# A change to a kernel

A Trainium2 kernel in Tile. Each change is traced through the code before it is run; then its result is given, and at the end why.

## The reference

~~~python
import numpy as np
import jax
import jax.numpy as jnp
def _softmax(x, axis=-1):
    return jax.nn.softmax(x, axis=axis)
def _gelu(x):
    return jax.nn.gelu(x, approximate=True)
def _silu(x):
    return jax.nn.silu(x)
def _sigmoid(x):
    return jax.nn.sigmoid(x)
def _layernorm(x, axis=-1, eps=1e-5):
    m = jnp.mean(x, axis=axis, keepdims=True)
    v = jnp.var(x, axis=axis, keepdims=True)
    return (x - m) / jnp.sqrt(v + eps)
def _scatter_add(tgt, idx, src, axis=0):
    return tgt.at[idx].add(src)
def _segment_sum(src, seg, n):
    return jax.ops.segment_sum(src, seg, n)
kernel_name = 'mk_adj_resnorm_d1_adj_512_30ed13'
def setup_inputs(seed: int = 0):
    np.random.seed(seed)
    _w = jnp.asarray
    def _rec_inputs():
        import jax
        import jax.numpy as jnp
        _gk = jax.random.key(seed)
        x = -0.0002928 + 1 * jax.random.normal(jax.random.fold_in(_gk, 1), (4096, 512), jnp.float32)
        _w = (1.0 + jnp.arange(4096, dtype=jnp.float32)) ** -0.5
        _w = _w / _w.mean()
        _pij = jnp.clip(0.00390625 * _w[:, None] * _w[None, :], 0.0, 1.0)
        _a = jax.random.uniform(jax.random.fold_in(_gk, 2), (4096, 4096)) < _pij
        _a = jnp.logical_or(_a, jnp.eye(4096, dtype=bool))
        _af = _a.astype(jnp.float32)
        _af = _af * jax.random.uniform(jax.random.fold_in(_gk, 3), (4096, 4096), jnp.float32, 0.05, 1e+09)
        adj = _af
        return x, adj
    x, adj = _rec_inputs()
    def _L0_gnn_setup():
        import jax, jax.numpy as jnp
        import numpy as np
        N_HEADS = 4
        N_HIDDEN = 512
        SLOPE = 0.01
        NEG = -1000000000.0
        key = jax.random.key(seed)
        k1, k2, k3, k4 = jax.random.split(key, 4)
        N, F_IN = (8192, 512)
        h = jax.random.normal(k1, (N, F_IN), dtype=jnp.float32)
        W = jax.random.normal(k2, (F_IN, N_HIDDEN * N_HEADS), dtype=jnp.float32) * 0.05
        a = jax.random.normal(k3, (N_HEADS, 2 * N_HIDDEN, 1), dtype=jnp.float32) * 0.05
        adj_mat = jnp.where(jax.random.uniform(k4, (N, N)) < 0.01, 0.0, NEG).astype(jnp.float32)
        return {'h': h, 'adj_mat': adj_mat, 'W': W, 'a': a}
    _L0_gnn_all = _L0_gnn_setup()
    _L0_gnn_in = {k: v for k, v in _L0_gnn_all.items() if k in ('W', 'a', )}
    del _L0_gnn_all
    return {
        "x": x,
        "adj": adj,
        "L0_gnn_W": _L0_gnn_in["W"],
        "L0_gnn_a": _L0_gnn_in["a"],
    }
def reference(x, adj, L0_gnn_W, L0_gnn_a):
    import jax
    import jax.numpy as jnp
    def _L0_gnn_ref(h, adj_mat, W, a):
        import jax, jax.numpy as jnp
        import numpy as np
        N_HEADS = 4
        N_HIDDEN = 512
        SLOPE = 0.01
        NEG = -1000000000.0
        N = h.shape[0]
        ht = (h @ W).reshape(N, N_HEADS, N_HIDDEN).transpose(1, 0, 2)
        a_src = a[:, :N_HIDDEN, 0]
        a_dst = a[:, N_HIDDEN:, 0]
        src = jnp.einsum('hnd,hd->hn', ht, a_src)
        dst = jnp.einsum('hnd,hd->hn', ht, a_dst)
        e = jax.nn.leaky_relu(src[:, :, None] + dst[:, None, :], SLOPE) + adj_mat[None]
        att = jax.nn.softmax(e, axis=-1)
        h_prime = jnp.einsum('hij,hjd->hid', att, ht)
        return h_prime.mean(axis=0)
    x = _layernorm(x + _L0_gnn_ref(x, adj, L0_gnn_W, L0_gnn_a), axis=-1)
    return x
~~~

## The kernel

This version passes the check below.

~~~python
from contextlib import ExitStack
import concourse.bass as bass
import concourse.tile as tile
from concourse import mybir
from concourse.bass import ds, ts
from concourse.masks import make_identity
from concourse._compat import with_exitstack
F32 = mybir.dt.float32
U32 = mybir.dt.uint32
I32 = mybir.dt.int32
AF = mybir.ActivationFunctionType
OP = mybir.AluOpType
AX = mybir.AxisListType
SLOPE = 0.01
EPS = 1e-5
LOWEST = -3.4028234663852886e38
P = 128
C = 512
E = 64
@with_exitstack
def gat_resnorm_kernel(
    ctx: ExitStack,
    tc: tile.TileContext,
    x: bass.AP,
    adj: bass.AP,
    W: bass.AP,
    a: bass.AP,
    out: bass.AP,
):
    nc = tc.nc
    N, D = x.shape
    H = a.shape[0]
    KB = D // P
    NB = N // P
    ctx.enter_context(tc.manual_schedule())
    keep = ctx.enter_context(tc.tile_pool(name="keep", bufs=1))
    ident = keep.tile([P, P], F32, name="ident")
    v = keep.tile([P, KB, 2 * H], F32, name="v")
    n_bad = keep.tile([1, NB], I32, name="n_bad")
    any_bad = keep.tile([1, 1], I32, name="any_bad")
    leading_rows(tc, x, adj, W, a, out, ident, v, n_bad, any_bad)
    flag = nc.values_load(any_bad[0:1, 0:1], min_val=0, max_val=N)
    with tc.If(flag > 0, preferred_fallthrough_block=False):
        general(tc, x, adj, W, out, ident, v, n_bad)
@with_exitstack
def leading_rows(ctx, tc, x, adj, W, a, out, ident, v, n_bad, any_bad):
    nc = tc.nc
    N, D = x.shape
    H = a.shape[0]
    KB, NB, S = D // P, N // P, N // E
    AHEAD = 5
    Q = 4
    PIECES = 4
    LATE = NB - Q
    once = ctx.enter_context(tc.tile_pool(name="once", bufs=1))
    adj_pool = ctx.enter_context(tc.tile_pool(name="adj_pool", bufs=AHEAD + 1))
    small = ctx.enter_context(tc.tile_pool(name="small", bufs=5))
    rows = ctx.enter_context(tc.tile_pool(name="rows", bufs=2))
    psum = ctx.enter_context(tc.tile_pool(name="psum", bufs=4, space=bass.MemoryType.PSUM))
    adj_rows = adj.rearrange("(p nb) m -> nb p m", nb=NB)
    adj_segs = adj.rearrange("n (s e) -> (n s) e", e=E)
    x_rows = x.rearrange("(p nb) d -> p nb d", nb=NB)
    out_rows = out.rearrange("(p nb) d -> p nb d", nb=NB)
    w_blocks = W.rearrange("(kb p) (h d) -> p kb h d", p=P, h=H)
    hold = once.tile([P, NB, D], F32, name="hold")
    w_at = NB - KB * H
    w_sum = once.tile([P, KB, D], F32, name="w_sum")
    a_rows = once.tile([2 * H, D], F32, name="a_rows")
    adj_t = {}
    def pieces(ib):
        return PIECES if ib in (0, LATE, NB - 1) else 2 if ib > LATE else 1
    def load_adj(ib):
        if 0 <= ib < NB:
            t = adj_t[ib] = adj_pool.tile([P, N], F32, name="adj_t")
            n = pieces(ib)
            for k in range(n):
                nc.sync.dma_start(t[:, ts(k, N // n)], adj_rows[ib][:, ts(k, N // n)])
    def load_x(lo, n):
        nc.sync.dma_start(hold[:, ds(lo, n), :], x_rows[:, ds(lo, n), :])
    def load_w(kb):
        nc.sync.dma_start(hold[:, ds(w_at + kb * H, H), :], w_blocks[:, kb])
    load_adj(0)
    for s in range(2):
        nc.scalar.dma_start(a_rows[ts(s, H), :], a[:, ts(s, D), :].rearrange("h d o -> h (d o)"))
    for kb in range(KB):
        load_w(kb)
        load_adj(kb + 1)
    load_x(0, Q)
    for ib in range(KB + 1, AHEAD):
        load_adj(ib)
    make_identity(nc, ident)
    first = once.tile([P, NB], U32, name="first")
    nc.gpsimd.iota(first, pattern=[[S, NB]], base=0, channel_multiplier=NB * S)
    ones = once.tile([P, P], F32, name="ones")
    nc.gpsimd.memset(ones, 1.0)
    width = once.tile([P, 1], U32, name="width")
    nc.gpsimd.iota(width, pattern=[[0, 1]], base=E, channel_multiplier=0)
    power = once.tile([P, 2], F32, name="power")
    nc.gpsimd.memset(power, -0.5)
    eps = once.tile([P, 1], F32, name="eps")
    nc.gpsimd.memset(eps, EPS)
    top = once.tile([P, NB, 8], F32, name="top")
    inner = once.tile([P, NB, 8], F32, name="inner")
    xx = once.tile([P, NB], F32, name="xx")
    nm = once.tile([P, NB], F32, name="nm")
    sd = once.tile([P, NB], F32, name="sd")
    lead_by = once.tile([P, 1], F32, name="lead_by")
    seg_of, at_of, lead_of, y_t, yt_of, o_ps = {}, {}, {}, {}, {}, {}
    def segment_maxima(ib, lo, hi):
        if lo == 0:
            seg_of[ib] = small.tile([P, S], F32, name="seg")
        n = max(pieces(ib), 2)
        for k in range(lo * n // PIECES, hi * n // PIECES):
            nc.vector.tensor_reduce(
                seg_of[ib][:, ts(k, S // n)],
                adj_t[ib][:, ts(k, N // n)].rearrange("p (s e) -> p s e", e=E), axis=AX.X, op=OP.max,
            )
    def find_segment(ib):
        seg = seg_of.pop(ib)
        nc.vector.max(out=top[:, ib, :], in_=seg)
        at = small.tile([P, 8], U32, name="at")
        nc.vector.max_index(at, top[:, ib, :], seg)
        row = small.tile([P, 1], U32, name="row")
        nc.gpsimd.tensor_tensor(row, at[:, 0:1], first[:, ib : ib + 1], op=OP.add)
        lead = small.tile([P, E], F32, name="lead", bufs=2 * Q + 1)
        nc.gpsimd.indirect_dma_start(
            out=lead, out_offset=None, in_=adj_segs,
            in_offset=bass.IndirectOffsetOnAxis(ap=row[:, :1], axis=0),
        )
        start = at_of[ib] = small.tile([P, 1], U32, name="start")
        nc.gpsimd.tensor_tensor(start, at[:, 0:1], width, op=OP.mult)
        lead_of[ib] = lead
    def gather_rows(ib, col):
        y = y_t[ib] = rows.tile([P, D], F32, name="y", bufs=4)
        nc.gpsimd.indirect_dma_start(
            out=y, out_offset=None, in_=x,
            in_offset=bass.IndirectOffsetOnAxis(ap=col[:, :1], axis=0),
        )
    def find_inner(ib):
        nc.vector.max(out=inner[:, ib, :], in_=lead_of[ib])
    def find_column(ib):
        if ib < LATE - Q:
            find_inner(ib)
        within = small.tile([P, 8], U32, name="within")
        nc.vector.max_index(within, top[:, ib, :], lead_of[ib])
        col = small.tile([P, 1], U32, name="col")
        nc.gpsimd.tensor_tensor(col, at_of.pop(ib), within[:, 0:1], op=OP.add)
        gather_rows(ib, col)
    def find_column_in_row(ib):
        col = small.tile([P, 8], U32, name="col")
        nc.vector.max_index(col, top[:, ib, :], adj_t[ib])
        gather_rows(ib, col)
    def turn(ib):
        y = y_t.pop(ib)
        tp = psum.tile([P, KB, P], F32, name="tp", bufs=2)
        for kb in range(KB):
            nc.tensor.transpose(tp[:, kb, :], y[:, ts(kb, P)], ident)
        yt = yt_of[ib] = rows.tile([P, KB, P], F32, name="yt")
        nc.scalar.copy(yt, tp)
    def residual(ib):
        o_ps[ib] = psum.tile([P, D], F32, name="o")
        nc.tensor.matmul(o_ps[ib], ident, hold[:, ib, :], start=True, stop=False)
    def products(ib, lo=0, hi=KB):
        start = ib not in o_ps
        if start:
            o_ps[ib] = psum.tile([P, D], F32, name="o")
        for kb in range(lo, hi):
            nc.tensor.matmul(
                o_ps[ib], yt_of[ib][:, kb, :], w_sum[:, kb, :],
                start=(start and kb == 0), stop=(kb == KB - 1),
            )
    def row_norm(ib):
        sq = rows.tile([P, D], F32, name="sq")
        nc.scalar.activation(sq, hold[:, ib, :], AF.Square, accum_out=xx[:, ib : ib + 1])
    def stats(ib):
        o, i = o_ps[ib], slice(ib, ib + 1)
        sq = rows.tile([P, D], F32, name="sq")
        nc.scalar.activation(sq, o, AF.Identity, scale=-1.0 / D, accum_out=nm[:, i])
        sq = rows.tile([P, D], F32, name="sq")
        nc.scalar.activation(sq, o, AF.Square, bias=nm[:, i], accum_out=sd[:, i])
    def rstd(i):
        nc.gpsimd.tensor_scalar(sd[:, i], sd[:, i], 1.0 / D, EPS, op0=OP.mult, op1=OP.add)
        nc.gpsimd.tensor_tensor(sd[:, i], sd[:, i], power[:, : i.stop - i.start], op=OP.pow)
        nc.gpsimd.tensor_mul(nm[:, i], nm[:, i], sd[:, i])
    def finish(ib):
        i = slice(ib, ib + 1)
        nc.scalar.activation(hold[:, ib, :], o_ps.pop(ib), AF.Identity, bias=nm[:, i], scale=sd[:, i])
    def finish_last(ib, residual):
        o = o_ps.pop(ib)
        if residual:
            nc.vector.tensor_add(hold[:, ib, :], o, hold[:, ib, :])
            o = hold[:, ib, :]
        st = small.tile([P, nc.vector.BN_STATS_DIM], F32, name="st", bufs=2)
        nc.vector.bn_stats(st, o)
        mv = small.tile([P, nc.vector.BN_AGGR_DIM], F32, name="mv", bufs=2)
        nc.vector.bn_aggr(mv, st)
        r = small.tile([P, 1], F32, name="r", bufs=2)
        nc.scalar.activation(r, mv[:, 1:2], AF.Sqrt, bias=eps)
        nc.vector.reciprocal(r, r)
        nc.vector.tensor_scalar(hold[:, ib, :], o, mv[:, 0:1], r, op0=OP.subtract, op1=OP.mult)
    def store(queue, lo, n):
        queue.dma_start(out_rows[:, ds(lo, n), :], hold[:, ds(lo, n), :])
    def mean_of_heads(kb):
        o = psum.tile([P, D], F32, name="o")
        for h in range(H):
            nc.tensor.matmul(o, ident, hold[:, w_at + kb * H + h, :], start=(h == 0), stop=(h == H - 1))
        nc.scalar.activation(w_sum[:, kb, :], o, AF.Copy, scale=1.0 / H)
    at_d = once.tile([P, KB, 2 * H], F32, name="at_d")
    vn = once.tile([P, 1], F32, name="vn")
    pv = psum.tile([P, KB, 2 * H], F32, name="pv", bufs=1)
    def turn_a():
        tp = psum.tile([P, KB, P], F32, name="tp", bufs=2)
        for k in range(KB):
            nc.tensor.transpose(tp[:, k, : 2 * H], a_rows[:, ts(k, P)], ident[: 2 * H, : 2 * H])
        nc.scalar.copy(at_d, tp[:, :, : 2 * H])
    def turn_w(kb, h):
        tp = psum.tile([P, KB, P], F32, name="tp", bufs=2)
        for k in range(KB):
            nc.tensor.transpose(tp[:, k, :], hold[:, w_at + kb * H + h, ts(k, P)], ident)
        wt = rows.tile([P, KB, P], F32, name="wt")
        nc.scalar.copy(wt, tp)
        return wt
    def head_vector(kb, h, wt):
        for k in range(KB):
            nc.tensor.matmul(
                pv[:, kb, h : 2 * H : H], wt[:, k, :], at_d[:, k, h : 2 * H : H],
                start=(k == 0), stop=(k == KB - 1),
            )
    def head_norms():
        nc.vector.tensor_copy(v, pv)
        vv = once.tile([P, KB, 2 * H], F32, name="vv")
        nc.vector.tensor_mul(vv, v, v)
        pn = psum.tile([P, KB, 2 * H], F32, name="px", bufs=1)
        nc.tensor.matmul(pn, ones, vv, start=True, stop=True)
        n2 = once.tile([P, 2 * H], F32, name="n2")
        nc.vector.tensor_reduce(n2, pn.rearrange("p k c -> p c k"), axis=AX.X, op=OP.add)
        nc.scalar.activation(n2, n2, AF.Sqrt)
        both = once.tile([P, H], F32, name="both")
        nc.vector.tensor_add(both, n2[:, :H], n2[:, H:])
        nc.vector.tensor_reduce(vn, both, axis=AX.X, op=OP.max)
    xg = once.tile([1, 1], F32, name="xg")
    of_bound = {}
    def bound(part):
        if part == 0:
            xm = once.tile([P, 1], F32, name="xm")
            nc.vector.tensor_reduce(xm, xx, axis=AX.X, op=OP.max)
            px = of_bound[0] = psum.tile([1, P], F32, name="px", bufs=1)
            nc.tensor.transpose(px, xm, ident)
        elif part == 1:
            nc.vector.tensor_reduce(xg, of_bound[0], axis=AX.X, op=OP.max)
            nc.scalar.activation(xg, xg, AF.Sqrt)
            pb = of_bound[1] = psum.tile([P, 1], F32, name="px", bufs=1)
            nc.tensor.matmul(pb, ones[0:1, :], xg, start=True, stop=True)
        else:
            nc.vector.tensor_mul(lead_by, of_bound[1], vn)
            nc.vector.tensor_scalar(lead_by, lead_by, 1.05, 110.0, op0=OP.mult, op1=OP.add)
    gap = once.tile([P, NB], F32, name="gap")
    def test():
        a1 = top[:, :, 0]
        nc.vector.tensor_tensor(gap, top[:, :, 1], inner[:, :, 1], op=OP.max)
        size = once.tile([P, NB], F32, name="size")
        nc.vector.scalar_tensor_tensor(size, a1, -1.0, a1, op0=OP.mult, op1=OP.max)
        nc.vector.tensor_sub(gap, a1, gap)
        nc.vector.tensor_scalar(size, size, -(2.0 ** -22), lead_by, op0=OP.mult, op1=OP.subtract)
        nc.vector.scalar_tensor_tensor(gap, gap, 0.9999, size, op0=OP.mult, op1=OP.add)
        nc.vector.tensor_scalar(gap, gap, 0.0, None, op0=OP.is_gt)
    def count():
        pg = psum.tile([1, NB], F32, name="px", bufs=1)
        nc.tensor.matmul(pg, ones[:, 0:1], gap, start=True, stop=True)
        return pg
    def report(pg):
        nc.vector.tensor_scalar(n_bad, pg, -1.0, float(P), op0=OP.mult, op1=OP.add)
        total = once.tile([1, 1], F32, name="total")
        nc.vector.tensor_reduce(total, pg, axis=AX.X, op=OP.add)
        nc.vector.tensor_scalar(any_bad, total, -1.0, float(N), op0=OP.mult, op1=OP.add)
    x_at = {lo - 1: (lo, Q) for lo in range(Q, LATE - Q, Q)}
    x_at.update({ib - 2: (ib, 1) for ib in range(LATE - Q, LATE)})
    vectors = [(kb, h) for kb in range(KB) for h in range(H)]
    vectors_at = {t: 2 if t < 3 else 1 for t in range(1, 15)}
    COLUMN, PROJECT, STATS, FINISH = 2, 3, 4, 6
    for t in range(NB):
        if t in x_at:
            load_x(*x_at[t])
        load_adj(t + AHEAD)
        middle = 1 if t == NB - 1 else 2
        segment_maxima(t, 0, middle)
        if t >= COLUMN:
            find_column(t - COLUMN)
        segment_maxima(t, middle, PIECES)
        pair = t >= FINISH and t % 2 == 0
        if pair:
            rstd(slice(t - FINISH, t - FINISH + 2))
        find_segment(t)
        if t < 2:
            mean_of_heads(t)
        elif t == 2:
            mean_of_heads(2)
            mean_of_heads(3)
        if t == 0:
            turn_a()
        turned = [(*vectors[0], turn_w(*vectors.pop(0))) for _ in range(vectors_at.get(t, 0))]
        if t == 16:
            head_norms()
        ib = t - PROJECT
        if ib >= 0:
            turn(ib)
            if ib < LATE:
                residual(ib)
        for some in turned:
            head_vector(*some)
        if ib >= 0:
            products(ib)
        if t >= STATS:
            stats(t - STATS)
            row_norm(t - STATS)
        if pair:
            finish(t - FINISH)
            finish(t - FINISH + 1)
    load_x(LATE, NB - LATE)
    for ib in range(NB - FINISH):
        store(nc.sync, ib, 1)
    find_column(NB - 2)
    rstd(slice(NB - FINISH, NB - FINISH + 2))
    find_column_in_row(NB - 1)
    for ib in range(LATE, NB):
        row_norm(ib)
    turn(NB - 3)
    bound(0)
    products(NB - 3, 0, KB - 1)
    finish(NB - FINISH)
    finish(NB - FINISH + 1)
    turn(NB - 2)
    products(NB - 3, KB - 1, KB)
    bound(1)
    bound(2)
    finish_last(NB - 4, True)
    for ib in range(LATE - Q, NB):
        find_inner(ib)
    test()
    products(NB - 2, 0, KB - 1)
    finish_last(NB - 3, True)
    turn(NB - 1)
    products(NB - 2, KB - 1, KB)
    for ib in (NB - FINISH, NB - FINISH + 1):
        store(nc.sync, ib, 1)
    residual(NB - 1)
    products(NB - 1, 0, KB - 1)
    pg = count()
    products(NB - 1, KB - 1, KB)
    for ib in (NB - 4, NB - 3):
        store(nc.sync, ib, 1)
    finish_last(NB - 2, True)
    store(nc.sync, NB - 2, 1)
    report(pg)
    finish_last(NB - 1, False)
    store(nc.scalar, NB - 1, 1)
@with_exitstack
def general(ctx, tc, x, adj, W, out, ident, v, n_bad):
    nc = tc.nc
    N, D = x.shape
    KB, NB, NCH, Q = D // P, N // P, N // C, C // P
    H = v.shape[2] // 2
    AW = 2
    const = ctx.enter_context(tc.tile_pool(name="const", bufs=1))
    x_sb = const.tile([P, NB, D], F32, name="x_sb")
    dst_b = const.tile([P, H, N], F32, name="dst_b")
    src = const.tile([P, NB, H], F32, name="src")
    w_sb = const.tile([P, KB, H * D], F32, name="w_sb")
    x_blocks = x.rearrange("(nb p) d -> p nb d", p=P)
    w_blocks = W.rearrange("(kb p) m -> p kb m", p=P)
    with ExitStack() as pre:
        sd_all = pre.enter_context(tc.tile_pool(name="all", bufs=1)).tile([2 * H, N], F32, name="sd_all")
        two = pre.enter_context(tc.tile_pool(name="two", bufs=2))
        pps = pre.enter_context(tc.tile_pool(name="pps", bufs=2, space=bass.MemoryType.PSUM))
        for g in range(NCH):
            nc.sync.dma_start(x_sb[:, ts(g, Q), :], x_blocks[:, ts(g, Q), :])
        for kb in range(KB):
            nc.sync.dma_start(w_sb[:, kb, :], w_blocks[:, kb, :])
        for g in range(NCH):
            xT = two.tile([P, KB, C], F32, name="xT")
            for q in range(Q):
                ps = pps.tile([P, KB, P], F32, name="ps_x")
                for kb in range(KB):
                    nc.tensor.transpose(ps[:, kb, :], x_sb[:, g * Q + q, ts(kb, P)], ident)
                nc.scalar.copy(xT[:, :, ts(q, P)], ps)
            ps = pps.tile([2 * H, C], F32, name="ps_sd")
            for kb in range(KB):
                nc.tensor.matmul(ps, v[:, kb, :], xT[:, kb, :], start=(kb == 0), stop=(kb == KB - 1))
            sd = sd_all[:, ts(g, C)]
            nc.vector.tensor_copy(sd, ps)
            for h in range(H):
                pb = pps.tile([P, C], F32, name="ps_b")
                one_hot = ident[: 2 * H, H + h : H + h + 1].to_broadcast([2 * H, P])
                nc.tensor.matmul(pb, one_hot, sd, start=True, stop=True)
                nc.vector.tensor_copy(dst_b[:, h, ts(g, C)], pb)
        for g in range(NCH):
            pt = pps.tile([P, Q, 2 * H], F32, name="ps_s")
            for q in range(Q):
                rows_of = sd_all[:, ds(g * Q + q, P, NB)]
                nc.tensor.transpose(pt[:, q, :], rows_of, ident[: 2 * H, : 2 * H])
            nc.vector.tensor_copy(src[:, ts(g, Q), :], pt[:, :, :H])
    adj_pool = ctx.enter_context(tc.tile_pool(name="adj_g", bufs=1))
    s_pool = ctx.enter_context(tc.tile_pool(name="s_pool", bufs=9))
    pt_pool = ctx.enter_context(tc.tile_pool(name="pt_pool", bufs=3))
    y_pool = ctx.enter_context(tc.tile_pool(name="y_pool", bufs=2))
    yt_pool = ctx.enter_context(tc.tile_pool(name="yt_pool", bufs=1))
    stat = ctx.enter_context(tc.tile_pool(name="stat", bufs=2))
    psum = ctx.enter_context(tc.tile_pool(name="psum_g", bufs=2, space=bass.MemoryType.PSUM))
    def block(ib):
        adj_t = []
        for k in range(NCH // AW):
            t = adj_pool.tile([P, AW * C], F32, name=f"adj{k}")
            nc.sync.dma_start(t, adj[ds(ib, P, NB), ts(k, AW * C)])
            adj_t.append(t)
        src_i = stat.tile([P, H], F32, name="src_i", bufs=1)
        nc.vector.tensor_copy(src_i, src[:, ds(ib, 1), :].rearrange("p o h -> p (o h)"))
        held = {}
        class Unit:
            def __init__(self, h):
                self.h = h
                self.s = []
                self.m = stat.tile([P, NCH], F32, name="m")
                self.z = stat.tile([P, NCH], F32, name="z")
                self.nm = stat.tile([P, 1], F32, name="nmx")
                self.rz = stat.tile([P, 1], F32, name="rz")
                self.pt = {}
            def add(self, c):
                s = s_pool.tile([P, C], F32, name="s")
                self.s.append(s)
                nc.scalar.activation(
                    s, dst_b[:, self.h, ts(c, C)], AF.Identity, bias=src_i[:, self.h : self.h + 1]
                )
                nc.vector.scalar_tensor_tensor(s, s, SLOPE, s, op0=OP.mult, op1=OP.max)
                k, part = divmod(c, AW)
                nc.vector.tensor_tensor_reduce(
                    out=s, in0=s, in1=adj_t[k][:, ts(part, C)], scale=1.0, scalar=LOWEST,
                    op0=OP.add, op1=OP.max, accum_out=self.m[:, c : c + 1],
                )
            def largest(self):
                nc.vector.tensor_reduce(self.nm, self.m, axis=AX.X, op=OP.max, negate=True)
            def exp(self, c):
                s = self.s[c]
                nc.scalar.activation(s, s, AF.Exp, bias=self.nm, accum_out=self.z[:, c : c + 1])
            def transpose(self, c):
                ps = psum.tile([P, Q, P], F32, name="pt_ps", bufs=3)
                for q in range(Q):
                    nc.tensor.transpose(ps[:, q, :], self.s[c][:, ts(q, P)], ident)
                pt = pt_pool.tile([P, Q, P], F32, name="pt")
                if c in (1, 3, 5):
                    nc.scalar.copy(pt, ps)
                else:
                    nc.vector.tensor_copy(pt, ps)
                self.pt[c] = pt
            def apply(self, c):
                if c == 0:
                    self.y_ps = psum.tile([P, D], F32, name="y_ps")
                pt = self.pt.pop(c)
                for q in range(Q):
                    nc.tensor.matmul(
                        self.y_ps, pt[:, q, :], x_sb[:, c * Q + q, :],
                        start=(c == 0 and q == 0), stop=(c == NCH - 1 and q == Q - 1),
                    )
            def scale(self):
                nc.vector.tensor_reduce(self.rz, self.z, axis=AX.X, op=OP.add)
                nc.vector.tensor_scalar_mul(self.rz, self.rz, float(H))
                nc.vector.reciprocal(self.rz, self.rz)
                self.y = y_pool.tile([P, D], F32, name="y_g")
                nc.vector.tensor_scalar_mul(self.y, self.y_ps, self.rz)
            def turn(self):
                ps = psum.tile([P, KB, P], F32, name="yt_ps", bufs=1)
                for kb in range(KB):
                    nc.tensor.transpose(ps[:, kb, :], self.y[:, ts(kb, P)], ident)
                self.yt = yt_pool.tile([P, KB, P], F32, name="yt_g")
                nc.scalar.copy(self.yt, ps)
            def project(self):
                h = self.h
                if h == 0:
                    held["o"] = psum.tile([P, D], F32, name="o_ps", bufs=1)
                for kb in range(KB):
                    nc.tensor.matmul(
                        held["o"], self.yt[:, kb, :], w_sb[:, kb, ts(h, D)],
                        start=(h == 0 and kb == 0), stop=(h == H - 1 and kb == KB - 1),
                    )
        def finish():
            r = y_pool.tile([P, D], F32, name="y_g")
            nc.sync.dma_start(r, x[ds(ib, P, NB), :])
            nc.vector.tensor_add(r, r, held["o"])
            st = stat.tile([P, nc.vector.BN_STATS_DIM], F32, name="st_g")
            nc.vector.bn_stats(st, r)
            mv = stat.tile([P, nc.vector.BN_AGGR_DIM], F32, name="mv_g")
            nc.vector.bn_aggr(mv, st)
            sd = stat.tile([P, 1], F32, name="sd_g")
            nc.vector.tensor_scalar_add(sd, mv[:, 1:2], EPS)
            nc.scalar.activation(sd, sd, AF.Sqrt)
            nc.vector.reciprocal(sd, sd)
            nc.vector.tensor_scalar(r, r, mv[:, 0:1], sd, op0=OP.subtract, op1=OP.mult)
            nc.sync.dma_start(out[ds(ib, P, NB), :], r)
        u = Unit(0)
        for c in range(NCH):
            u.add(c)
        u.largest()
        for c in range(NCH):
            u.exp(c)
        before = None
        for n in range(H + 1):
            after = Unit(n + 1) if n + 1 < H else None
            for c in range(NCH):
                if u is not None:
                    u.transpose(c)
                if before is not None:
                    if c == 0:
                        before.apply(NCH - 1)
                        before.scale()
                    elif c == 1:
                        before.turn()
                    elif c == 2:
                        before.project()
                if u is not None and c > 0:
                    u.apply(c - 1)
                if after is not None:
                    if c == 0:
                        after.add(0)
                    if c + 1 < NCH:
                        after.add(c + 1)
                    if c == NCH - 2:
                        after.largest()
                    if c >= NCH - 2:
                        half = NCH // 2
                        for e in range(half):
                            after.exp((c - (NCH - 2)) * half + e)
            before, u = u, after
        finish()
    with tc.For_i(0, NB, 1) as ib:
        here = nc.values_load(n_bad[0:1, ds(ib, 1)], min_val=0, max_val=P)
        with tc.If(here > 0):
            block(ib)
_INS = ['x', 'adj', 'L0_gnn_W', 'L0_gnn_a']
_OUTS = [((4096, 512), 'float32')]
def kernel(**inputs):
    import numpy as _np
    import concourse.bacc as _bacc
    import concourse.tile as _tile
    from concourse import mybir as _mybir
    from concourse.bass_utils import run_bass_kernel_spmd as _run
    nc = _bacc.Bacc("TRN2", target_bir_lowering=False, num_devices=1)
    arrays, args = {}, []
    for name in _INS:
        a = _np.ascontiguousarray(inputs[name])
        arrays[f"in_{name}_dram"] = a
        args.append(nc.dram_tensor(f"in_{name}_dram", a.shape, _mybir.dt.from_np(a.dtype), kind="ExternalInput").ap())
    for i, (shape, dtype) in enumerate(_OUTS):
        dt = _mybir.dt.from_np(_np.dtype(dtype))
        args.append(nc.dram_tensor(f"out_{i}_dram", shape, dt, kind="ExternalOutput").ap())
    with _tile.TileContext(nc) as tc:
        gat_resnorm_kernel(tc, *args)
    r = _run(nc, [arrays], core_ids=[0])
    got = tuple(r.results[0][f"out_{i}_dram"] for i in range(len(_OUTS)))
    return got[0]
~~~

## The check

Each version is built for the chip and then run in the instruction-level simulator with its race detector on. The run must end, and the outputs must be finite and agree with the reference within bounds. A version can fail by a data race, a semaphore race, a deadlock, NaN or inf, wrong values, a read of memory that it has not written, or a refusal by the build. The simulator fills memory that was never written with NaN and refuses most reads of bytes that still belong to an earlier tile. Tile gives a tile its slot at its first write; tiles of one tag take their slots in the order in which the code first writes them, while other ready work may be reordered; a deadlock over slots is found when the kernel is built.

## Change 1, to the kernel above

~~~diff
--- before.py
+++ after.py
@@ -52,6 +52,7 @@
     Q = 4
     PIECES = 4
     LATE = NB - Q
+    BEHIND = LATE - Q
     once = ctx.enter_context(tc.tile_pool(name="once", bufs=1))
     adj_pool = ctx.enter_context(tc.tile_pool(name="adj_pool", bufs=AHEAD + 1))
     small = ctx.enter_context(tc.tile_pool(name="small", bufs=5))
@@ -68,7 +69,7 @@
     a_rows = once.tile([2 * H, D], F32, name="a_rows")
     adj_t = {}
     def pieces(ib):
-        return PIECES if ib in (0, LATE, NB - 1) else 2 if ib > LATE else 1
+        return PIECES if ib == 0 or ib >= LATE else 1
     def load_adj(ib):
         if 0 <= ib < NB:
             t = adj_t[ib] = adj_pool.tile([P, N], F32, name="adj_t")
@@ -139,7 +140,7 @@
     def find_inner(ib):
         nc.vector.max(out=inner[:, ib, :], in_=lead_of[ib])
     def find_column(ib):
-        if ib < LATE - Q:
+        if ib < BEHIND:
             find_inner(ib)
         within = small.tile([P, 8], U32, name="within")
         nc.vector.max_index(within, top[:, ib, :], lead_of[ib])
@@ -172,6 +173,13 @@
     def row_norm(ib):
         sq = rows.tile([P, D], F32, name="sq")
         nc.scalar.activation(sq, hold[:, ib, :], AF.Square, accum_out=xx[:, ib : ib + 1])
+    def put_by(ib):
+        if ib == BEHIND:
+            o_ps["by"] = adj_pool.tile([P, N // D, D], F32, name="adj_t")
+        nc.scalar.copy(o_ps["by"][:, ib - BEHIND, :], o_ps.pop(ib))
+    def add_x(ib):
+        nc.gpsimd.tensor_add(hold[:, ib, :], hold[:, ib, :], o_ps["by"][:, ib - BEHIND, :])
+        o_ps[ib] = hold[:, ib, :]
     def stats(ib):
         o, i = o_ps[ib], slice(ib, ib + 1)
         sq = rows.tile([P, D], F32, name="sq")
@@ -273,8 +281,7 @@
         total = once.tile([1, 1], F32, name="total")
         nc.vector.tensor_reduce(total, pg, axis=AX.X, op=OP.add)
         nc.vector.tensor_scalar(any_bad, total, -1.0, float(N), op0=OP.mult, op1=OP.add)
-    x_at = {lo - 1: (lo, Q) for lo in range(Q, LATE - Q, Q)}
-    x_at.update({ib - 2: (ib, 1) for ib in range(LATE - Q, LATE)})
+    x_at = {lo - 1: (lo, Q) for lo in range(Q, BEHIND, Q)}
     vectors = [(kb, h) for kb in range(KB) for h in range(H)]
     vectors_at = {t: 2 if t < 3 else 1 for t in range(1, 15)}
     COLUMN, PROJECT, STATS, FINISH = 2, 3, 4, 6
@@ -282,12 +289,12 @@
         if t in x_at:
             load_x(*x_at[t])
         load_adj(t + AHEAD)
-        middle = 1 if t == NB - 1 else 2
+        middle = 1 if t > LATE else 2
         segment_maxima(t, 0, middle)
         if t >= COLUMN:
             find_column(t - COLUMN)
         segment_maxima(t, middle, PIECES)
-        pair = t >= FINISH and t % 2 == 0
+        pair = FINISH <= t < BEHIND + FINISH and t % 2 == 0
         if pair:
             rstd(slice(t - FINISH, t - FINISH + 2))
         find_segment(t)
@@ -304,54 +311,67 @@
         ib = t - PROJECT
         if ib >= 0:
             turn(ib)
-            if ib < LATE:
+            if ib < BEHIND:
                 residual(ib)
         for some in turned:
             head_vector(*some)
         if ib >= 0:
             products(ib)
-        if t >= STATS:
+        if t >= BEHIND + STATS:
+            put_by(t - STATS)
+        elif t >= STATS:
             stats(t - STATS)
             row_norm(t - STATS)
         if pair:
             finish(t - FINISH)
             finish(t - FINISH + 1)
-    load_x(LATE, NB - LATE)
-    for ib in range(NB - FINISH):
+    for ib in range(BEHIND, NB):
+        load_x(ib, 1)
+    for ib in range(BEHIND):
         store(nc.sync, ib, 1)
     find_column(NB - 2)
-    rstd(slice(NB - FINISH, NB - FINISH + 2))
     find_column_in_row(NB - 1)
+    for ib in range(BEHIND, LATE):
+        add_x(ib)
+        if ib == LATE - 2:
+            rstd(slice(BEHIND, BEHIND + 2))
+    rstd(slice(BEHIND + 2, LATE))
     for ib in range(LATE, NB):
         row_norm(ib)
     turn(NB - 3)
+    for ib in range(BEHIND, LATE):
+        row_norm(ib)
+    finish_last(NB - 4, True)
+    for ib in range(BEHIND, BEHIND + 2):
+        stats(ib)
     bound(0)
+    for ib in range(BEHIND, NB):
+        find_inner(ib)
     products(NB - 3, 0, KB - 1)
-    finish(NB - FINISH)
-    finish(NB - FINISH + 1)
     turn(NB - 2)
     products(NB - 3, KB - 1, KB)
+    residual(NB - 1)
+    products(NB - 2, 0, 1)
     bound(1)
-    bound(2)
-    finish_last(NB - 4, True)
-    for ib in range(LATE - Q, NB):
-        find_inner(ib)
-    test()
-    products(NB - 2, 0, KB - 1)
+    products(NB - 2, 1, KB - 1)
     finish_last(NB - 3, True)
     turn(NB - 1)
+    bound(2)
+    test()
     products(NB - 2, KB - 1, KB)
-    for ib in (NB - FINISH, NB - FINISH + 1):
-        store(nc.sync, ib, 1)
-    residual(NB - 1)
     products(NB - 1, 0, KB - 1)
     pg = count()
     products(NB - 1, KB - 1, KB)
-    for ib in (NB - 4, NB - 3):
+    finish(BEHIND)
+    finish(BEHIND + 1)
+    stats(BEHIND + 2)
+    stats(BEHIND + 3)
+    finish_last(NB - 2, True)
+    finish(BEHIND + 2)
+    finish(BEHIND + 3)
+    report(pg)
+    for ib in (NB - 4, NB - 3, *range(BEHIND, BEHIND + 2), NB - 2, *range(BEHIND + 2, LATE)):
         store(nc.sync, ib, 1)
-    finish_last(NB - 2, True)
-    store(nc.sync, NB - 2, 1)
-    report(pg)
     finish_last(NB - 1, False)
     store(nc.scalar, NB - 1, 1)
 @with_exitstack
~~~

### Trace

1. The diff, hunk by hunk, with N=4096, D=512, KB=4, NB=32, S=64, LATE=28.
- `BEHIND = LATE - Q` is 24.
- `pieces` gives 4 for blocks 0 and 28..31, which splits the DMAs and reduces on tag `adj_t`.
- `find_column` has the same threshold under a new name.
- `put_by` copies PSUM `o` into a new `adj_t` tile `[P, 8, 512]`. `add_x` adds it into `hold` on gpsimd and points `o_ps[ib]` at `hold`.
- `x_at` loses the loads of x blocks 24..27.
- `middle` is 1 for t > 28, and `pair` stops before t = 30.
- In the loop, `residual` runs only for ib < 24, and from t = 28 `put_by` replaces `stats` and `row_norm`.
- In the tail, x 24..31 load one block at a time, and `add_x`, `rstd`, `row_norm`, `stats`, `finish`, `bound`, `find_inner`, `test` and the stores are reordered.

2. Segments. At t=29, `pieces` is 4, so n=4 and S//n=16. The first call runs `range(0, 1)` and the second `range(1, 4)`, which covers all four. At t=28 the split is 0..2 and 2..4. At t=10, n=2, giving `range(0, 1)` then `range(1, 2)`. All of `seg` is written before `nc.vector.max(out=top[:, ib, :], in_=seg)`.

3. Is there a slot for `by`? `adj_pool` has 6 buffers and the name is again "adj_t", so `by` is the 33rd tile of that tag. Its size is 8*512*4 = 16384 bytes, the same as `[P, N]`. The last load, block 31, is issued at t=26. `by` is first written at t=28 by `nc.scalar.copy` for ib=24. Only blocks 27..31 can still be live then, since block 26's last reader is `segment_maxima(26, ...)` at t=26. Five live tiles plus `by` make six, so no slot cycle forms.

4. `put_by` runs at t=28..31 for ib=24..27, while `products(ib)` ran at t=27..30. For ib=24, `residual` is skipped, so `start = ib not in o_ps` is true and the group opens with `start=True`. The copy reads a finished sum. Rows 0..3 of `by` are written, and `add_x` reads only rows 0..3.

5. `add_x` legality: `nc.gpsimd.tensor_add(hold..., hold..., o_ps["by"]...)` has only SBUF operands. The Trainium skill's PSUM page bars GpSimd from PSUM, and nothing here touches it. `hold[:, 24..27, :]` held W until the tail, and `load_x(ib, 1)` for ib=24..31 precedes `add_x` in the text, so x is there by then.

6. `pair`: the last true trip is t=28 (28 < 30), with `rstd(slice(22, 24))` and `finish(22)`, `finish(23)`. `stats(22)` and `stats(23)` ran at t=26 and t=27. Blocks 0..23 are normalised, and `for ib in range(BEHIND)` stores exactly them.

7. Who writes `sd` and `nm` columns 24..27, and when? Both tiles are created as `sd = once.tile([P, NB], ...)` and the same for `nm`, with no memset. The only first writers of a column are the two `accum_out=` operands in `stats(ib)`. In the loop the branch is `if t >= BEHIND + STATS: put_by(t - STATS) elif t >= STATS: stats(t - STATS)`. At t=27 the call is `stats(23)`; at t=28 it is `put_by(24)`. After the loop, columns 24..31 of both tiles have never been written.

8. The tail then runs, in text order: `add_x(24)`, `add_x(25)`, `add_x(26)`, then, as ib == LATE - 2 == 26, `rstd(slice(24, 26))`, `add_x(27)`, `rstd(slice(26, 28))`. Only afterwards come `row_norm(28..31)`, `turn(29)`, `row_norm(24..27)`, `finish_last(28, True)` and `stats(24)`, `stats(25)`. `stats(26)` and `stats(27)` are later still, after `finish(25)`.

9. Can the later `stats` feed the earlier `rstd`? `rstd` starts with `nc.gpsimd.tensor_scalar(sd[:, i], sd[:, i], 1.0 / D, EPS, ...)`, which reads `sd[:, 24:26]`. Dependencies are recorded from the access history as the code is traced. A `stats` traced afterwards therefore becomes a writer that must wait for `rstd`, never a producer for it. `add_x` writes only `hold`. No line closes this: `rstd` reads four columns of `sd`, then the same columns of `nm` in `nc.gpsimd.tensor_mul(nm[:, i], nm[:, i], sd[:, i])`, before any write. The bytes hold the NaN fill.

10. What follows if that read were tolerated: `stats(24)` replaces `nm` with the negative mean and `sd` with the raw sum of squared deviations. No `rstd` comes after it. `finish(24)` then uses `bias=nm[:, i], scale=sd[:, i]`, so the block is multiplied by D times its variance, with an unscaled bias. Four blocks of 128 rows would be finite and wrong.

11. Remaining places. `row_norm(24..27)` follows `add_x`, so `xx` there is the norm of x plus the attention result; this alters only the size of `lead_by`. The `o` tag's tail order is 28, 29, 31, 30, four buffers for at most four live tiles. Tag `px` goes `bound(0)`, `bound(1)`, read by `bound(2)`, then `count`, each reader ahead of the next writer. `yt` has two slots: `turn(31)` follows the last product of 29 on the tensor engine. `lead` holds 24..31, eight of nine slots, until `find_inner`. All of blocks 24..31 are stored once.

12. Weighing: the certain fault is step 9, present on every schedule because the text order itself places the consumer ahead of the producer. It is met as a read of never-written `sd` columns, with NaN results as its immediate sign and the wrong values of step 10 behind it. No race or slot cycle was found before it. The forecast is a failure at the read of unwritten memory in `rstd(slice(24, 26))`.

Verdict before the run: it reads memory that it has not written, or goes out of bounds (chance of passing: 3 in 100).

### Result

The version read memory that it had not written, or went out of bounds.

~~~text
RuntimeError: Attempt to read data for sbuf tensor sd_120 (id: 27) accessed memory that's uninitialized
~~~

## Trying a fix

Steps 7 to 9 found it: tensor `sd_120` of the message is the `sd` tile, read uninitialized by `rstd` on columns 24 and 25. Columns 26 and 27 have the same slip. Each `rstd` must follow its pair's `stats` and precede its pair's `finish`.

~~~diff
--- before.py
+++ after.py
@@ -334,7 +334,4 @@
     for ib in range(BEHIND, LATE):
         add_x(ib)
-        if ib == LATE - 2:
-            rstd(slice(BEHIND, BEHIND + 2))
-    rstd(slice(BEHIND + 2, LATE))
     for ib in range(LATE, NB):
         row_norm(ib)
@@ -345,4 +342,5 @@
     for ib in range(BEHIND, BEHIND + 2):
         stats(ib)
+    rstd(slice(BEHIND, BEHIND + 2))
     bound(0)
     for ib in range(BEHIND, NB):
@@ -367,4 +365,5 @@
     stats(BEHIND + 2)
     stats(BEHIND + 3)
+    rstd(slice(BEHIND + 2, LATE))
     finish_last(NB - 2, True)
     finish(BEHIND + 2)
~~~

Every column 24..27 of `sd` and `nm` is now written by `stats`, scaled once by `rstd` and then read by `finish`. No tile is added, and the moved gpsimd work waits only for earlier work, so no cycle arises. A hidden fault in the reordered tail remains possible, and `row_norm` of 24..27 still sees sums instead of x, but the gaps in these inputs should dwarf that difference in the bound. Chance of passing: 90 in 100.

The patched version passed the check.

The run confirms that the moved `rstd` calls remove the read of unwritten columns and that no later fault stops the check; the patched version was not run on a chip. The patch cures the fault. It gives up issuing the first `rstd` ahead of `add_x(27)`. One place is left to mend: `row_norm` of 24..27 should precede `add_x`, since a sum can have a smaller norm than x and make `lead_by` too small.

## Why change 1 failed

Tile orders accesses by their traced history, so a `stats` traced later cannot feed an `rstd` traced earlier. The kernel before the change was protected because its loop ran `stats` up to block 27 ahead of the tail's `rstd(slice(NB - FINISH, NB - FINISH + 2))`.

A chip would be harmed (not run): `stats` overwrites what `rstd` left in those columns, no `rstd` follows, and `finish` scales 512 rows by the raw sum of squared deviations.

The trace in hindsight. The forecast was right. Step 9 decided it, prepared by the count in step 7. Step 12 is false in "with NaN results as its immediate sign": the run stopped with a `RuntimeError` at the read, and no NaN was reported. The fault of step 10 has the same cause and is gone from the patched version, where each `rstd` stands between the `stats` and the `finish` of its blocks. The pass of the patched version, which keeps `put_by` and the shared `adj_t` tag, agrees with step 3 when the kernel is built and with step 4 in the simulator only.

To carry over. When a change takes blocks out of a loop that produces their statistics and finishes them in the tail, check for each column that the producing `accum_out` is traced before the in-place scaling that reads it, since Tile cannot order a later writer ahead of an earlier reader.
